# A change to a kernel

A Trainium2 kernel in raw Bass for eight cores. Each change is traced through the code before it is run; then its result is given, and at the end why.

## The inputs

From the reference program:

~~~python
kernel_name = 'mk_hybrid_d1_jaxref_1024_317c5b'
~~~

The reference program's inputs, by name, type and shape, before any split over the cores:

~~~text
L0_attn_a_x: float32 [8, 2048, 1024]
L0_attn_a_q_proj_weight: float32 [1024, 1024]
L0_attn_a_k_proj_weight: float32 [1024, 1024]
L0_attn_a_v_proj_weight: float32 [1024, 1024]
L0_attn_a_o_proj_weight: float32 [1024, 1024]
L0_attn_b_Wq: float32 [1024, 1024]
L0_attn_b_Wv: float32 [1024, 1024]
L0_attn_b_Wg: float32 [1024, 1024]
L0_attn_b_Wo: float32 [1024, 1024]
L0_attn_b_beta: float32 [16]
L0_attn_b_ln_gamma: float32 [1024]
L0_attn_b_ln_beta: float32 [1024]
L0_ffn_gw1: float32 [256, 1024]
L0_ffn_gb1: float32 [256]
L0_ffn_gw2: float32 [8, 256]
L0_ffn_gb2: float32 [8]
L0_ffn_qWm: float32 [1024, 1024]
L0_ffn_qU: float32 [8, 1024, 16]
L0_ffn_qS: float32 [8, 16]
L0_ffn_qV: float32 [8, 16, 1024]
L0_ffn_qb: float32 [1024]
L0_ffn_kWm: float32 [1024, 1024]
L0_ffn_kU: float32 [8, 1024, 16]
L0_ffn_kS: float32 [8, 16]
L0_ffn_kV: float32 [8, 16, 1024]
L0_ffn_kb: float32 [1024]
L0_ffn_vWm: float32 [1024, 1024]
L0_ffn_vU: float32 [8, 1024, 16]
L0_ffn_vS: float32 [8, 16]
L0_ffn_vV: float32 [8, 16, 1024]
L0_ffn_vb: float32 [1024]
L0_ffn_oWm: float32 [1024, 1024]
L0_ffn_oU: float32 [8, 1024, 16]
L0_ffn_oS: float32 [8, 16]
L0_ffn_oV: float32 [8, 16, 1024]
L0_ffn_ob: float32 [1024]
~~~

## The kernel

This version passes the check below. Parts that the changes do not touch are left out, as marked.

~~~python
import numpy as np
import ml_dtypes
import concourse.bass as bass
import concourse.mybir as mybir
from concourse.bass_utils import run_bass_kernel_spmd
F32 = mybir.dt.float32
BF16 = mybir.dt.bfloat16
AF = mybir.ActivationFunctionType
ALU = mybir.AluOpType
AX = mybir.AxisListType
D = 1024
T = 2048
ND = 8
NT = 16
NP = 8
DH = 64
CH = 512
QU = 256
EPS = 1e-5
ASCALE = float(DH) ** -0.5
NRING = 6
VW = 66
FFN = ("f1", "f2")
PREV = {"a": "x", "f1": "a", "b": "f1", "f2": "b"}
# ... lines 25 to 29 left out
SLOTS = {"a": 2, "f1": 2, "f2": 2}
PVBANKS = (6,)
FBANKS = {"a": (7, 4, 5), "f1": (7, 4, 5), "f2": (7, 4, 5)}
# ... lines 33 to 42 stand in the diff
def set_of(L, cc):
    return cc if L == "a" else cc // 2
def load_of(cc):
    return (0, 0, 1, 2)[cc]
def ev(*key):
    return ("e",) + key
class Job:
    def __init__(self, key, eng, dur, prio, pre):
        self.key, self.eng, self.dur, self.prio = key, eng, dur, prio
        self.pre = set(pre)
# ... lines 53 to 55 left out
        self.key, self.n, self.each, self.prio = key, n, each, prio
        self.pre = set(pre)
        self.step = step
# ... lines 59 to 61 left out
class Plan:
    def __init__(self):
        self.jobs, self.groups = {}, {}
        self.tiles, self.units = [], []
        self.order = {e: [] for e in ("PE", "ACT", "DVE", "POOL", "SP")}
# ... lines 67 to 70 left out
    def job(self, key, eng, dur, prio, pre=(), nbytes=0):
        assert key not in self.jobs, key
        j = Job(key, eng, dur, prio, [x for x in pre if x is not None])
        j.nbytes = nbytes
        self.jobs[key] = j
    def group(self, key, n, prio, pre, eng, dur, epre=(), each=C_MM, step=2, hold=()):
        g = Group(key, n, each, prio, [x for x in pre if x is not None], step,
                  [x for x in hold if x is not None])
        self.groups[key] = g
        self.job(ev(*key), eng, dur, prio - 1000, [key] + list(epre))
    def run(self):
        jobs, groups, tiles = self.jobs, self.groups, self.tiles
# ... lines 83 to 105 left out
        si = pi = 0
# ... lines 107 to 109 left out
        mode = "f"
# ... lines 111 to 122 left out
        for L in ("a", "f1", "f2"):
            for j, i in enumerate([i for i in range(nS) if tiles[i]["L"] == L]):
                slot[i] = j % SLOTS[L]
        def done_layer():
            return si > 0 and tiles[si]["L"] != tiles[si - 1]["L"]
# ... lines 128 to 131 left out
            ns = SLOTS[tiles[i]["L"]]
# ... lines 133 to 136 left out
        def pick_pe():
            nonlocal si, pi, att, mode, now
            if si < nS and not att and tile_ok(si):
                t = tiles[si]
                if si == 0 or tiles[si - 1]["L"] == t["L"] or ("E", si - 1) in done:
                    att = True
# ... lines 143 to 149 stand in the diff
                    self.order["PE"].append(("S", si, [self.user.get(2 * s), self.user.get(2 * s + 1)]))
                    self.user[2 * s] = self.user[2 * s + 1] = ("E", si)
                    k = ("S", si)
                    si += 1
                    return d, [k]
# ... lines 155 to 161 stand in the diff
                    pi += 1
                    return d, [k]
            best = None
# ... lines 165 to 180 left out
            mode = "f"
# ... lines 182 to 206 left out
                return FBANKS[tiles[min(si, nS - 1)]["L"] if si < nS and not done_layer() else tiles[si - 1]["L"]]
# ... lines 208 to 224 left out
        while len(done) < total:
            for e in free:
                if free[e]:
                    r = pick(e)
                    if r is not None:
                        free[e] = False
                        d, ks = r
# ... lines 232 to 254 left out
                if k[0] == "E" and tiles[k[1]]["end"]:
# ... lines 256 to 258 left out
    k, L = key[0], key[1]
# ... lines 260 to 268 left out
def build_plan():
    P = Plan()
    job, group = P.job, P.group
    def where(key):
        return "ACT" if on_act(key) else "DVE"
    units = []
    for L in ("a", "f1", "f2"):
# ... lines 276 to 284 left out
    pos = {u: UBASE[u[0]] + i % 64 for i, u in enumerate(units)}
    P.units = units
    P.uidx = uidx
    cpair = {}
    def lastu(L, p):
        return ("ue", uidx[(L, p, 7)])
    tiles = P.tiles
    P.utile = {}
    for u, (L, p, c) in enumerate(units):
        n = c + 1 if L == "a" else 8
        for m in range(n):
# ... lines 296 to 304 left out
            if m == 0:
                k = u - len(PVBANKS)
                if k >= 0:
                    ppre.append(("ue", k))
                if u in (64, 128):
# ... lines 310 to 336 stand in the diff
    sq_of = []
    def guard(L, x, p, s, prio):
        ks = []
        for cc in sets_of(L)[s]:
# ... lines 341 to 343 left out
            pre = [ev(x, L, p, cc)]
            if i >= 3:
                pre.append(sq_of[i - 3])
                P.sqbefore[("sq", L, x, p, cc)] = sq_of[i - 3]
# ... lines 348 to 354 stand in the diff
            pre += [ev("N", L, "K", p, s)] + ([("neg", L, p, s - 1)] if s else [])
        else:
# ... lines 357 to 363 stand in the diff
    for j in range(2):
        job(("wv", L, j), "POOL", 1.2, 0.2 if j == 0 else 0.3, [("wk", L, 1, 0)] if j else [], 2097152)
    job(("wo", L), "POOL", 1.2, 30, [ev("V", L, 7, 1)], 4194304)
    seq = [(s, p) for s in range(3) for p in range(NP)]
    for i, (s, p) in enumerate(seq):
        ccs = [[0, 1], [2], [3]]
        due = pos[(L, p, 2 * ccs[s][0])]
        for x in "kq":
            pre = []
            if i >= 2:
                s2, p2 = seq[i - 2]
                pre = [(x.upper(), L, p2, cc) for cc in ccs[s2]]
            job(("w" + x, L, p, s), "POOL", 1.2, due - 6 + (0.1 if i == 0 else 0), pre, 524288)
        for cc in ccs[s]:
# ... lines 378 to 384 stand in the diff
    for t in range(NT):
# ... lines 386 to 392 stand in the diff
        nx = NXO[L]
        for t in range(NT):
            d = due(t)
            pre = list(free0)
# ... lines 397 to 403 left out
            got = [("xl", L, t)]
            if L in FFN:
                job(("ob", L, t), "POOL", 2.4, d - 1, [("xl", L, t), ("obl", L)])
# ... lines 407 to 413 stand in the diff
            if L in ("a", "b"):
                job(("pr", L, t), "DVE", 1.25, d + 0.4, [ev("T", L, t)])
    out_proj("a", lambda t: (34 + 1.5 * t if t < 8 else 50 + 3 * (t - 8) if t < 12 else 63 + 0.02 * t), usedx, [("wo", "a")])
    rawseq = []
    for L in FFN:
        B = UBASE[L]
        prv = PREV[L]
        if L == "f1":
# ... lines 422 to 425 left out
            vfree = [lastu("a", 7)]
            wvfree = [[("V", "a", t, j) for t in range(NT)] for j in range(2)]
            wofree = [("O", "a", 15, 0), ("O", "a", 15, 1)]
            kt_hi = [lastu("a", p) for p in range(4, NP)]
            kt_lo = [lastu("a", p) for p in (0, 1)]
        else:
# ... lines 432 to 435 left out
            vfree = [("vone", L)]
            wvfree = [[("O", "f1", 15, 0), ("O", "f1", 15, 1)]] * 2
            wofree = [("O", "b", 15, 0), ("O", "b", 15, 1)]
# ... lines 439 to 459 left out
            job(("lu" + x, L), "DVE", 1.1, -2900 + i, [("g7", L), ("ru" + x, L)])
        for c in range(4):
            group(("XV", L, c), ND, B - 1 + 0.01 * c, xT(L, c) + [("vd", L)], "ACT", 0.8)
# ... lines 463 to 469 stand in the diff
        items = []
        for p in range(NP):
            items += [("K", p), ("Q", p)]
# ... lines 473 to 477 left out
        for it in items:
            kind, p = it
            r = len(rawseq)
            due = pos[(L, p, 0)] if kind in "KQ" else (pos[(L, p + 1, 0)] if p + 1 < NP else B + 47)
            if kind == "U":
                due = B + 4
            pre = list(misc_free)
# ... lines 485 to 488 left out
            if kind == "U":
                job(("luo", L), "DVE", 1.1, due, [name, ("g7", L)] + xnm_free)
                rawseq.append((name, [("luo", L)]))
# ... lines 492 to 498 stand in the diff
            x = kind
            for i in range(2):
# ... lines 501 to 507 stand in the diff
                if p <= 1:
                    epre = [("g2", L)]
                if p >= 5:
                    epre = allv
            for cc in range(4):
                ep = list(epre)
                if x == "Q" and p == 0 and cc <= 1:
                    ep = [("xs", prv, t) for t in range(12, 16)]
                d = due - 0.8 + 0.05 * cc
                if x == "Q":
                    d = (due if cc < 2 else pos[(L, p, 4)]) - 0.75 + 0.05 * (cc % 2)
# ... lines 519 to 525 stand in the diff
                guard(L, "K", p, s, pos[(L, p, 0)] - 0.4)
                guard(L, "Q", p, s, pos[(L, p, 4 * s)] - 0.35)
                neg(L, p, s, 0)
        job(("obl", L), "SP", 0.08, B + 40, allx, 524288)
        weo = [ev("EO", L, b, j) for b in range(ND) for j in range(2)]
# ... lines 531 to 536 stand in the diff
    job(("wo", "b"), "POOL", 1.2, B - 10, [("V", "f1", t, j) for t in range(NT) for j in range(2)], 4194304)
    att_end = lastu("f1", 7)
# ... lines 539 to 558 stand in the diff
        group(("bs", "b", c, 1), ND, b0 + 0.95, [("ysq", c, d) for d in range(ND)], "DVE", 0.5,
              epre=[("bst3", c - 1)] if c else [])
# ... lines 561 to 581 left out
    def wait_ge(self, sem, v):
        if v and v > self.seen.get(sem.name, 0):
            self.seen[sem.name] = v
            self.e.wait_ge(sem, v)
def build_program():
    nc = bass.Bass("TRN2", target_bir_lowering=False)
    P = build_plan()
    tiles, units = P.tiles, P.units
    dr = {}
    def din(name, shape, dtype=F32):
        dr[name] = nc.dram_tensor(name, shape, dtype, kind="ExternalInput")
# ... lines 593 to 618 left out
    dr["y"] = nc.dram_tensor("y", [T, D], F32, kind="ExternalOutput")
    dr["Xs"] = nc.dram_tensor("Xs", [T, D], F32, kind="Internal")
    def sb(name, shape, dt):
        return nc.alloc_sbuf_tensor(name, shape, dt)
    XA = sb("XA", [128, 16384], BF16)
    XB = sb("XB", [128, 16384], BF16)
    KT = sb("KT", [128, 16384], BF16)
# ... lines 626 to 630 left out
    WVT = {"a": W1, "f1": W1, "f2": W2}
    WOT = {"a": W2, "f1": W2, "b": W1, "f2": W1}
# ... lines 633 to 639 stand in the diff
    GB1, GB2 = CST[:, 16:18], CST[:, 18:26]
    FS = CST[:, 26:30]
    BETA, GAM, BET = CST[:, 30:38], CST[:, 38:46], CST[:, 46:54]
    PW = sb("PW", [128, 3], F32)
# ... lines 644 to 649 stand in the diff
    KMX = sb("KMX", [128, 64], F32)
    RC = sb("RC", [128, 8], F32)
# ... lines 652 to 659 left out
    WK = [mi(6), mi(7)]
    WQ = [mi(8), mi(9)]
    RAW = [mi(10, 2).bitcast(F32), mi(12, 2).bitcast(F32)]
    LVT = {"k": mi(14), "q": mi(15), "o": mi(18)}
    LU = {"k": mi(16), "q": mi(17), "o": mi(19)}
# ... lines 665 to 669 left out
    LUV = KT[:, 11264:12288]
# ... lines 671 to 675 left out
    BM = [mi(14 + i).bitcast(F32) for i in range(3)]
    Z1 = [mi(17 + i).bitcast(F32) for i in range(2)]
    ZW = mi(21).bitcast(F32)
# ... lines 679 to 691 left out
    def tdst(L, t):
        b = (t // 4) * 4096
        return ARE[ARENA[NEXT[L]][0]][:, b:b + 4096].rearrange(
            "p (a n) -> p a n", a=ND)[:, :, (t % 4) * 128:(t % 4 + 1) * 128]
# ... lines 696 to 701 stand in the diff
        if L in ("x", "a"):
            return mi(18 + t % 2)
# ... lines 704 to 727 left out
    number([k for k in P.order["DVE"] if k[0] == "e"])
    number([k for k in P.order["ACT"] if k[0] == "e"])
# ... lines 730 to 736 stand in the diff
    assert [k for k in P.order["ACT"] if k[0] == "E"] == [("E", i) for i in range(len(tiles))]
    nd = {}
    def landed(keys):
# ... lines 740 to 746 stand in the diff
    wslot = {}
    for i, (s, p) in enumerate(wseq):
# ... lines 749 to 753 left out
        nd[k] = 16 * (i // 2 + 1)
    for i, L in enumerate(("a", "f1", "f2")):
        for j in range(2):
            nd[("wv", L, j)] = 16 * (i + 1)
    for i, L in enumerate(FFN):
        for k in ("gl", "vd", "vb", "lvtk", "lvtq", "lvto", "ruv", "ruk", "ruq", "obl"):
            nd[(k, L)] = 16 * (i + 1)
    sem = nc.alloc_semaphore
# ... lines 762 to 776 stand in the diff
    dWV = [sem(f"d_wv{i}") for i in range(2)]
    dWO = [sem("d_woa"), sem("d_wob")]
    dGL, dVD, dVB, dOB = sem("d_gl"), sem("d_vd"), sem("d_vb"), sem("d_obl")
    dLV = {x: sem("d_lvt" + x) for x in "kqo"}
    dRU = {x: sem("d_ru" + x) for x in "vkq"}
    dBW = {x: sem("d_bw" + x) for x in "vqg"}
    dCI, dCO = sem("d_ident"), sem("d_const")
    NCO = 12
    def emptied(t, key):
        t.wait_ge(aE if on_act(key) else vE, n[ev(*key)])
    def xready(t, L, c):
        for tt in range(4 * c, 4 * c + 4):
            emptied(t, ("T", PREV[L], tt))
    fidx = {"f1": 0, "f2": 1}
    with nc.Block("main") as blk:
        @blk.tensor
        def _(t_):
# ... lines 794 to 905 left out
            for st in pe:
                k = st[0]
                if k == "F":
                    _, key, i0, i1, before = st
# ... lines 910 to 919 left out
                elif k == "S":
# ... lines 921 to 929 left out
                    for kb in range(2):
                        ks = KT[:, p * 2048 + (2 * c["m"] + kb) * 128:p * 2048 + (2 * c["m"] + kb + 1) * 128]
# ... lines 932 to 964 left out
                elif k == "g2":
# ... lines 966 to 968 left out
                    t.wait_ge(vU, P.uidx[("a" if L == "f1" else "f1", 7, 7)] + 1)
# ... lines 970 to 980 left out
                    ins.then_inc(tG, 1)
        @blk.scalar
# ... lines 983 to 991 stand in the diff
                    i = st[1]
                    c = tiles[i]
                    L, p = c["L"], c["p"]
                    s.wait_ge(gNG, n[("neg", L, p, set_of(L, c["c"] // 2))])
# ... lines 996 to 999 left out
                    s_.activation(RING[i % NRING], PSD[P.slot[i]][:], AF.Exp, bias=NEGC[:, nc_:nc_ + 1],
                                  scale=ASCALE if L == "a" else 1.0).then_inc(aX, 1)
                elif k == "e":
# ... lines 1003 to 1006 left out
                    if key[0] == "T":
                        src = o.bitcast(BF16).rearrange("p (a n) -> p a n", a=ND)
                        s_.copy(tdst(L, a[0]), src).then_inc(aE, 1)
# ... lines 1010 to 1012 left out
                    elif key[0] == "XV":
                        s_.copy(XVV[:, a[0] * CH:(a[0] + 1) * CH], o).then_inc(aE, 1)
                    elif key[0] == "bg":
                        c, d = a
                        if c >= 2:
                            s.wait_ge(gBA, n[("ba", c - 2, d)])
                        s_.activation(GT[c % 2][d], o, AF.Silu).then_inc(aE, 1)
                elif k == "ysq":
                    _, c, d = st
                    emptied(s, ("bq", "b", c, d))
# ... lines 1023 to 1028 stand in the diff
                    s_.activation(BM[1], BM[1], AF.Ln, bias=EPSC).then_inc(aSF, 1)
                    nself[0] += 1
                    s.wait_ge(aSF, nself[0])
                    s_.activation(BM[2], BM[1], AF.Exp, scale=-0.5).then_inc(aB2, 1)
                elif k == "g3":
                    L = st[1]
                    s.wait_ge(tG, 2 * fidx[L] + 1)
                    for i in range(2):
                        s_.activation(SM[:, 8 + i:9 + i], GB[:, i:i + 1], AF.Relu,
                                      bias=GB1[:, i:i + 1], scale=1.0 / T).then_inc(aG, 1)
                elif k == "g6":
                    L = st[1]
                    s.wait_ge(vG, 12 * fidx[L] + 4)
                    s_.activation(SM[:, 32:40], SM[:, 16:24], AF.Exp, bias=SM[:, 31:32]).then_inc(aG, 1)
        @blk.vector
        def _(v_):
# ... lines 1045 to 1048 left out
            def chain(ins):
                nself[0] += 1
                ins.then_inc(vSF, 1)
            def join():
                v.wait_ge(vSF, nself[0])
            def gchain(ins):
                ngate[0] += 1
                ins.then_inc(vG, 1)
            def gjoin():
# ... lines 1058 to 1063 stand in the diff
                    o = BK[P.groups[key].bank]
                    v.wait_ge(tF, n[key])
                    if kind == "T":
                        ins = v_.tensor_copy(tdst(L, a[0]), o.bitcast(BF16).rearrange("p (a n) -> p a n", a=ND))
                    elif kind == "V":
                        dst = vtile(a[0], a[1])[:, :, 0:DH]
                        src = o.rearrange("p (h n) -> p h n", n=DH)
                        if L in FFN:
                            v.wait_ge(dVB, nd[("vb", L)])
# ... lines 1073 to 1076 left out
                    elif kind == "K":
                        p, cc = a
                        dst = KT[:, p * 2048 + cc * CH:p * 2048 + (cc + 1) * CH]
                        if L in FFN:
                            if p <= 1:
                                v.wait_ge(tG, 2 * fidx[L] + 1)
                            elif p >= 5:
                                for tt in range(NT):
                                    for j in range(2):
# ... lines 1086 to 1091 stand in the diff
                        dst = ctx(L, p, cc * CH, CH)
                        if L in FFN:
                            if p == 0 and cc <= 1:
                                for tt in range(12, 16):
                                    v.wait_ge(dXS[tt % NXO[PREV[L]]], nd[("xs", PREV[L], tt)])
# ... lines 1097 to 1131 left out
                    elif kind == "bv":
# ... lines 1133 to 1136 left out
                        else:
                            v.wait_ge(vSF, car_at[d])
# ... lines 1139 to 1141 left out
                    elif kind == "bq":
# ... lines 1143 to 1145 left out
                            v.wait_ge(tF, n[("bs", "b", c - 2, 0)])
                        chain(v_.tensor_copy(CAR[:, d:d + 1], ST[d % 2][:, CH - 1:CH]))
                        car_at[d] = nself[0]
                        ins = v_.tensor_tensor(YB[c % 2][d], o, ST[d % 2], ALU.mult)
# ... lines 1150 to 1156 stand in the diff
                    u = st[1]
                    L, p, c = units[u]
                    nt = c + 1 if L == "a" else 8
# ... lines 1160 to 1164 left out
                    if u >= 2:
                        v.wait_ge(tF, n[("C", "", u - 2)])
                    v_.tensor_tensor(CTOK[u % 2].rearrange("p (g n) -> p g n", g=4), acc[:, :, 0:DH],
                                     rc.unsqueeze(2).broadcast_to([128, 4, DH]), ALU.mult).then_inc(vU, 1)
# ... lines 1169 to 1175 stand in the diff
                    x = xo(L, tt)
                    for j in range(2):
# ... lines 1178 to 1180 left out
                    v_.bn_aggr(MV[tt % 2][:], STT[tt % 2][:]).then_inc(vL1, 1)
                elif k == "ln2":
                    _, L, tt = st
                    v.wait_ge(vL1, n[("ln1", L, tt)])
                    v.wait_ge(gRS, n[("rs", L, tt)])
# ... lines 1186 to 1191 left out
                elif k == "pr":
                    _, L, tt = st
                    emptied(v, ("T", L, tt))
                    v_.reduce_sum(PRT[:, tt * 8:(tt + 1) * 8], tdst(L, tt), AX.X).then_inc(vPR, 1)
                elif k == "bst1":
# ... lines 1197 to 1203 left out
                    v_.tensor_sub(BM[1], BM[1], BM[2]).then_inc(vB1, 1)
                elif k == "bst3":
                    c = st[1]
                    v.wait_ge(aB2, c + 1)
                    v_.tensor_mul(BM[0], BM[0], BM[2]).then_inc(vB3, 1)
                elif k == "ba1":
                    _, c, d = st
                    v.wait_ge(aB2, c + 1)
                    pd_ = (c, d - 2) if d >= 2 else (c - 1, d + 6)
                    if pd_[0] >= 0:
                        v.wait_ge(gBA, n[("ba",) + pd_])
                    v_.scalar_tensor_tensor(Z1[d % 2], YB[c % 2][d], GAM[:, d:d + 1], BM[2],
                                            ALU.mult, ALU.mult).then_inc(vA1, 1)
# ... lines 1217 to 1224 stand in the diff
                        v.wait_ge(vPR, n[("pr", PREV[L], tt)])
                    gchain(v_.reduce_sum(SM[:, 0:8], PRT[:].rearrange("p (t a) -> p a t", a=8), AX.X))
                elif k == "g5":
# ... lines 1228 to 1251 left out
                elif k in ("luv", "luk", "luq"):
# ... lines 1253 to 1256 left out
                    dst = LUV if x == "v" else LU[x]
                    v_.tensor_scalar(dst, RU[x], SM[:, 60 + i:61 + i], None, ALU.mult).then_inc(vLU, 1)
                elif k == "luo":
# ... lines 1260 to 1265 left out
                    v_.tensor_scalar(LU["o"], RAW[rawslot[raw]], SM[:, 63:64], None,
                                     ALU.mult).then_inc(vLO, 1)
        @blk.gpsimd
        def _(g_):
            g = Eng(g_)
            nself = [0]
            def chain(ins):
                nself[0] += 1
                ins.then_inc(gSF, 1)
            def join():
                g.wait_ge(gSF, nself[0])
            def ones_columns():
# ... lines 1278 to 1288 stand in the diff
                    _, L, tt = st
                    g.wait_ge(vL1, n[("ln1", L, tt)])
                    chain(g_.tensor_scalar(RSD[tt % 2][:, 0:1], MV[tt % 2][:, 1:2], EPS, None, ALU.add))
                    join()
                    g_.tensor_tensor(RSD[tt % 2][:, 1:2], RSD[tt % 2][:, 0:1], MHALF,
                                     ALU.pow).then_inc(gRS, 1)
                elif k == "sq":
                    _, L, x, p, cc = st
# ... lines 1297 to 1301 left out
                    g_.tensor_mul(SQ[slot], src, src).then_inc(gSQ, 1)
                elif k == "neg":
                    _, L, p, s = st
# ... lines 1305 to 1325 left out
                    g_.tensor_scalar(NEGC[:, j:j + 1], NEGC[:, j:j + 1],
                                     -(ASCALE if L == "a" else 1.0), None, ALU.mult).then_inc(gNG, 1)
                elif k == "mk":
                    i = st[1]
                    g.wait_ge(aX, i + 1)
                    g.wait_ge(dCO, 16 * NCO)
                    r = RING[i % NRING].rearrange("p (h b n) -> p h b n", h=2, b=4)[:, :, 0:4:3, :]
                    g_.tensor_mul(r, r, TRI[:].unsqueeze(1).unsqueeze(1).broadcast_to([128, 2, 2, 128])
                                  ).then_inc(gMK, 1)
                elif k == "ob":
                    _, L, tt = st
# ... lines 1337 to 1350 stand in the diff
                    emptied(g, ("bg", "b", c, d))
                    if c == 0:
                        for tt in range(12, 16):
                            g.wait_ge(dXS[tt % NXO["f1"]], nd[("xs", "f1", tt)])
                    g_.tensor_mul(ctx("b", d, c * CH, CH), Z1[d % 2], GT[c % 2][d]).then_inc(gBA, 1)
                elif k == "vone":
                    for d in range(ND):
                        g.wait_ge(gBA, n[("ba", 3, d)])
                    ones_columns().then_inc(gVO, 1)
                elif k == "wv":
                    _, L, j = st
                    if L == "f1":
                        for tt in range(NT):
                            g.wait_ge(tF, n[("V", "a", tt, j)])
# ... lines 1365 to 1382 left out
                elif k in ("wk", "wq"):
                    _, L, p, s = st
# ... lines 1385 to 1389 left out
                    dst = (WK if k == "wk" else WQ)[i % 2]
# ... lines 1391 to 1398 left out
                elif k in ("lvtk", "lvtq", "lvto"):
# ... lines 1400 to 1403 left out
                    else:
                        for d in range(ND):
                            g.wait_ge(gBA, n[("ba", 3, d)])
# ... lines 1407 to 1409 left out
                    g_.dma_start(LVT[k[3]], dr["fVT" + k[3]][:]).then_inc(dLV[k[3]], 16)
                elif k == "bw":
                    x = st[1]
                    for p in ((7,) if x == "g" else range(4)):
                        g.wait_ge(vU, P.uidx[("f1", p, 7)] + 1)
                    g_.dma_start(BW["b" + x].rearrange("q (d j) -> q d j", d=ND),
                                 dr["bW" + x][:].rearrange("d q j -> q d j")).then_inc(dBW[x], 16)
# ... lines 1417 to 1428 stand in the diff
                for tt in range(NT):
                    for j in range(2):
                        q.wait_ge(tF, n[("V", L, tt, j)])
# ... lines 1432 to 1435 left out
            p_.dma_start(IDENTB[:], dr["IDENTB"][:]).then_inc(dCI, 16)
            for st in P.order["SP"]:
                k = st[0]
                if k == "xl":
# ... lines 1440 to 1447 stand in the diff
                        elif L == "a":
                            for p in range(NP):
                                for cc in range(2):
                                    for x in "KQ":
                                        q.wait_ge(tF, n[(x, L, p, cc)])
                            for t2 in range(8):
                                for j in range(2):
                                    q.wait_ge(tF, n[("V", L, t2, j)])
# ... lines 1456 to 1460 left out
                        if tt >= nx:
                            q.wait_ge(dXS[tt % nx], nd[("xs", L, tt - nx)])
                            if L != "f2":
                                q.wait_ge(vL2, n[("ln2", L, tt - nx)])
# ... lines 1465 to 1474 stand in the diff
                        emptied(q, ("O", L, tt, j))
                    p_.dma_start(dr[DST[L]][tt * 128:(tt + 1) * 128, :], xo(L, tt)
                                 ).then_inc(dXS[tt % NXO[L]], 16)
                elif k == "gl":
# ... lines 1479 to 1481 left out
                    else:
                        q.wait_ge(tF, n[("bv", "b", 3, 7)])
                    p_.dma_start(GW1, dr["gw1"][:]).then_inc(dGL, 16)
# ... lines 1485 to 1499 left out
                elif k == "raw":
                    _, L, kind, p = st
# ... lines 1502 to 1508 left out
                    if i >= 2:
                        _, L2, kind2, p2 = P.rawseq[i - 2]
# ... lines 1511 to 1525 left out
def host_inputs(inp):
# ... lines 1527 to 1556 left out
    d["gb2"] = c(np.tile(a("L0_ffn_gb2").reshape(1, 8), (128, 1)))
# ... lines 1558 to 1573 left out
~~~

## The check

Each version is built for the chip and then run in the instruction-level simulator with its race detector on. The run must end, and the outputs must be finite and agree with the reference within bounds. A version can fail by a data race, a semaphore race, a deadlock, NaN or inf, wrong values, a read of memory that it has not written, or a refusal by the build. The simulator fills memory that was never written with NaN and refuses most reads of bytes that still belong to an earlier tile.

## Change 1, to the kernel above

~~~diff
--- before.py
+++ after.py
@@ -33,10 +33,9 @@
 NXO = {"x": 4, "a": 4, "f1": 4, "b": 4, "f2": 4}
 UBASE = {"a": 0, "f1": 64, "b": 128, "f2": 192}
 C_MM = 0.217
-C_SWITCH = 0.1
-C_S = 0.24
-C_PV = 0.32
-C_OPEN = 0.12
+C_SWITCH = 0.095
+C_S = 0.216
+C_PV = 0.262
 LAT = {"PE": 0.12, "ACT": 0.1, "DVE": 0.08, "POOL": 0.1, "SP": 0.05}
 def sets_of(L):
     return [[0], [1], [2], [3]] if L == "a" else [[0, 1], [2, 3]]
@@ -143,7 +142,7 @@
             if att and si < nS and tile_ok(si) and slot_free(si):
                 full = sum(1 for j in range(max(0, si - 3), si) if ("E", j) not in done)
                 two = si + 1 < nS and tile_ok(si + 1) and slot_free(si + 1)
-                if mode == "s" or two or full <= 1 or tiles[si]["last"]:
+                if mode == "s" or two or full <= (0 if tiles[si]["L"] == "a" and tiles[si]["c"] < 6 else 1):
                     d = C_S + (C_SWITCH if mode != "s" else 0)
                     mode = "s"
                     s = slot[si]
@@ -155,7 +154,7 @@
             if pi < si and ("S", pi) in done:
                 t = tiles[pi]
                 if all(k in done for k in t["ppre"]):
-                    d = C_PV + (C_SWITCH if mode == "s" else 0) + (C_OPEN if t["first"] else 0)
+                    d = C_PV + (C_SWITCH if mode == "s" else 0)
                     mode = "f"
                     self.order["PE"].append(("PV", pi))
                     k = ("PV", pi)
@@ -310,27 +309,27 @@
                     ppre.append(("g5", L))
             tiles.append(dict(L=L, p=p, c=c, m=m, u=u, first=m == 0, last=m == n - 1, diag=diag,
                               spre=spre, ppre=ppre, end=(u in (63, 127, 191) and m == n - 1)))
-            job(("E", i), "ACT", 1.05, -2000 + i * 1e-3,
+            job(("E", i), "ACT", 0.997, -2000 + i * 1e-3,
                 [("S", i), ("neg", L, p, set_of(L, c // 2))] + ([("PV", i - NRING)] if i >= NRING else []))
             if diag:
-                job(("mk", i), "POOL", 1.05, -2000, [("E", i)])
+                job(("mk", i), "POOL", 1.2, -2000, [("E", i)])
             if m == n - 1:
-                job(("ue", u), "DVE", 1.0, -2000,
+                job(("ue", u), "DVE", 0.72, -2000,
                     [("PV", i)] + ([("C", "", u - 2)] if u >= 2 else []))
-                group(("C", "", u), 2, -500 + pos[(L, p, c)] * 1e-3, [("ue", u)], "DVE", 0.36, each=0.08)
+                group(("C", "", u), 2, -500 + pos[(L, p, c)] * 1e-3, [("ue", u)], "DVE", 0.3, each=0.055)
     def ctx_ready(L, t):
         return [ev("C", "", uidx[(L, p, t // 2)]) for p in range(NP)]
     def norm(L, t, prio, pre):
         two = [("ln2", L, t - 2)] if t >= 2 else [("ln2", PREV[L], 14 + t)] if L != "x" else []
-        job(("ln1", L, t), "DVE", 1.65, prio - 0.02, pre + two)
-        job(("rs", L, t), "POOL", 0.3, prio - 1000, [("ln1", L, t)])
-        job(("ln2", L, t), "DVE", 0.88, prio - 0.03,
+        job(("ln1", L, t), "DVE", 1.7, prio - 0.02, pre + two)
+        job(("rs", L, t), "POOL", 0.85, prio - 1000, [("ln1", L, t)])
+        job(("ln2", L, t), "DVE", 1.2 if L in FFN else 0.95, prio - 0.03,
             [("rs", L, t)] + ([("T", L, t - 2)] if t >= 2 else [("T", "x", 14 + t)] if L == "a" else []))
         e = where(("T", L, t))
-        group(("T", L, t), ND, prio, [("ln2", L, t)], e, 1.0 if e == "ACT" else 0.72, each=0.055, step=8)
+        group(("T", L, t), ND, prio, [("ln2", L, t)], e, 1.02 if e == "ACT" else 0.7, each=0.055, step=8)
     for t in range(NT):
         due = pos[("a", 0, t // 2)] - 0.4 + 0.01 * (t % 2)
-        job(("xl", "x", t), "SP", 0.08, due, [("ln2", "x", t - 4)] if t >= 4 else [], 524288)
+        job(("xl", "x", t), "SP", 0.08, due, [("ln2", "x", t - 8 if t < 12 else t - 4)] if t >= 8 else [("ln1", "x", t - 4)] if t >= 4 else [], 524288)
         norm("x", t, due, [("xl", "x", t)])
     sqn = [0]
     P.sqslot, P.sqbefore = {}, {}
@@ -348,7 +347,7 @@
             job(("sq", L, x, p, cc), "POOL", 1.05, prio, pre)
             sq_of.append(("N", L, x, p, s))
             ks.append(("sq", L, x, p, cc))
-        group(("N", L, x, p, s), len(ks), prio, ks, "DVE", 0.66)
+        group(("N", L, x, p, s), len(ks), prio, ks, "DVE", 0.7)
     def neg(L, p, s, prio):
         pre = [ev("N", L, "Q", p, s)]
         if L == "a":
@@ -357,7 +356,7 @@
             pre += [ev("N", L, "K", p, z) for z in (0, 1)]
             if s == 1:
                 pre.append(("neg", L, p, 0))
-        job(("neg", L, p, s), "POOL", 1.2, -1500, pre)
+        job(("neg", L, p, s), "POOL", 1.35, -1500, pre)
     def xT(L, c):
         return [ev("T", PREV[L], t) for t in range(4 * c, 4 * c + 4)]
     L = "a"
@@ -378,7 +377,8 @@
             d = pos[(L, p, 2 * cc)]
             for x in "KQ":
                 group((x, L, p, cc), ND, d - 0.3 + (0.01 if x == "Q" else 0),
-                      xT(L, cc) + [("w" + x.lower(), L, p, s)], "DVE", 0.72)
+                      xT(L, cc) + [("w" + x.lower(), L, p, s)], "DVE", 0.7,
+                      epre=[("ln2", "x", t) for t in range(4, 8)] if x == "K" and p >= 4 else [])
             for x in "KQ":
                 guard(L, x, p, cc, d - 0.2)
             neg(L, p, cc, d)
@@ -386,7 +386,7 @@
         for j in range(2):
             group(("V", L, t, j), ND, pos[(L, 4 * j, t // 2)] - 0.25 + 0.01 * (t % 2),
                   [ev("T", "x", t), ("wv", L, j)], where(("V", L, t, j)),
-                  0.85 if where(("V", L, t, j)) == "ACT" else 0.72)
+                  0.6 if where(("V", L, t, j)) == "ACT" else 0.72)
     usedx = [(x, L, p, cc) for x in "KQ" for p in range(NP) for cc in (0, 1)]
     usedx += [("V", L, t, j) for t in range(8) for j in range(2)]
     def out_proj(L, due, free0, w, dst_first=()):
@@ -407,7 +407,7 @@
                 got = [("ob", L, t)]
             c = ctx_ready(L, t) if L != "b" else [("ba", t // 4, dd) for dd in range(ND)]
             for j in range(2):
-                group(("O", L, t, j), ND, d + 0.01 * j, c + list(w) + got, "DVE", 0.74)
+                group(("O", L, t, j), ND, d + 0.01 * j, c + list(w) + got, "DVE", 0.7)
             job(("xs", L, t), "SP", 0.08, d - 5, [ev("O", L, t, j) for j in range(2)], 524288)
             if L != "f2":
                 norm(L, t, d + 0.5, [ev("O", L, t, j) for j in range(2)])
@@ -463,7 +463,7 @@
         for t in range(NT):
             for j in range(2):
                 group(("V", L, t, j), ND + 1, (B - 0.9 if j == 0 else B + 6 * 4 - 3) + 0.01 * t,
-                      [ev("T", prv, t), ("wv", L, j)] + vfree, "DVE", 0.74,
+                      [ev("T", prv, t), ("wv", L, j)] + vfree, "DVE", 0.7,
                       epre=[("vb", L)], hold=[ev("XV", L, t // 4), ("luv", L)])
         allv = [ev("V", L, t, j) for t in range(NT) for j in range(2)]
         allx = [("V", L, t, j) for t in range(NT) for j in range(2)] + [("XV", L, c) for c in range(4)]
@@ -492,7 +492,7 @@
                 continue
             if kind == "O":
                 for j in range(2):
-                    group(("EO", L, p, j), 1, due + 0.1, [("luo", L), ("lvto", L)] + wofree, "DVE", 0.74,
+                    group(("EO", L, p, j), 1, due + 0.1, [("luo", L), ("lvto", L)] + wofree, "DVE", 0.7,
                           epre=[name])
                 rawseq.append((name, [ev("EO", L, p, j) for j in range(2)]))
                 continue
@@ -501,7 +501,7 @@
                 pre = [("lvt" + x.lower(), L), ("lu" + x.lower(), L)]
                 if p >= 2:
                     pre += [(x, L, p - 2, cc) for cc in range(4)]
-                group(("E" + x, L, p, i), 4, due - 1.5, pre, "DVE", 0.74, epre=[name], each=0.06, step=4)
+                group(("E" + x, L, p, i), 4, due - 1.5, pre, "DVE", 0.7, epre=[name], each=0.06, step=4)
             rawseq.append((name, [ev("E" + x, L, p, i) for i in range(2)]))
             epre = []
             if x == "K":
@@ -519,7 +519,7 @@
                 if p == 0:
                     d = B - 0.95 + 0.005 * cc
                 group((x, L, p, cc), ND, d,
-                      xT(L, cc) + [ev("E" + x, L, p, i) for i in range(2)], "DVE", 0.74, epre=ep)
+                      xT(L, cc) + [ev("E" + x, L, p, i) for i in range(2)], "DVE", 0.7, epre=ep)
                 allx.append((x, L, p, cc))
         for p in range(NP):
             for s in range(2):
@@ -531,6 +531,8 @@
         out_proj(L, lambda t, B=B: B + (48 + 1.1 * t if t < 12 else 63 + 0.02 * t), allx, weo)
     P.rawseq = [r[0] for r in rawseq]
     B = UBASE["b"]
+    job(("ngam",), "DVE", 0.1, 20, [ev("V", "a", 8, 0)])
+    job(("lam",), "ACT", 1.5, 0, [lastu("f1", 7)])
     job(("bw", "v"), "POOL", 1.2, B - 9, [lastu("f1", p) for p in range(4)], 4194304)
     job(("bw", "q"), "POOL", 1.2, B - 8, [lastu("f1", p) for p in range(4)], 4194304)
     job(("bw", "g"), "POOL", 1.2, B - 7, [lastu("f1", 7)], 4194304)
@@ -539,20 +541,20 @@
     for c in range(4):
         b0 = B + 8 * c
         for d in range(ND):
-            group(("bv", "b", c, d), ND, b0 + 0.1 * d, xT("b", c) + [("bw", "v"), att_end], "DVE", 0.95,
-                  epre=[ev("bq", "b", c, d - 2) if d >= 2 else (ev("bq", "b", c - 1, d + 6) if c else None),
+            group(("bv", "b", c, d), ND, b0 + 0.1 * d, xT("b", c) + [("bw", "v"), att_end], "DVE", 1.28,
+                  epre=[("lam",), ev("bq", "b", c, d - 2) if d >= 2 else (ev("bq", "b", c - 1, d + 6) if c else None),
                         ev("bq", "b", c - 1, d) if c else None])
             group(("bq", "b", c, d), ND, b0 + 0.1 * d + 0.05, xT("b", c) + [("bw", "q"), att_end], "DVE", 0.8,
                   epre=[ev("bv", "b", c, d)] + ([("ba", c - 2, d)] if c >= 2 else []))
             job(("ysq", c, d), "ACT", 0.7, b0, [ev("bq", "b", c, d)] + ([("bs", "b", c - 1, 1)] if c else []))
             group(("bg", "b", c, d), ND, b0 + 3 + 0.1 * d, xT("b", c) + [("bw", "g")], "ACT", 0.75,
                   epre=[("ba", c - 2, d)] if c >= 2 else [])
-            job(("bw1", c, d), "POOL", 0.9, b0 + 0.1 * d,
+            job(("bw1", c, d), "ACT", 0.64, b0 + 0.1 * d,
                 [("bst3", c), ("ba2", c, d - 1) if d else (("ba2", c - 1, 7) if c else None)])
-            job(("ba1", c, d), "DVE", 0.8, b0 + 4 + 0.1 * d,
+            job(("ba1", c, d), "DVE", 0.97, b0 + 4 + 0.1 * d,
                 [("bst2", c)] + [("ba", c, d - 2) if d >= 2 else (("ba", c - 1, d + 6) if c else None)])
-            job(("ba2", c, d), "DVE", 0.75, b0 + 4 + 0.1 * d, [("ba1", c, d), ("bw1", c, d)])
-            job(("ba", c, d), "POOL", 1.0, b0 + 0.1 * d,
+            job(("ba2", c, d), "DVE", 0.69, b0 + 4 + 0.1 * d, [("ba1", c, d), ("bw1", c, d)])
+            job(("ba", c, d), "POOL", 1.23, b0 + 0.1 * d,
                 [("ba2", c, d), ev("bg", "b", c, d)] + ([("xs", "f1", t) for t in range(12, 16)] if c == 0 else []))
         group(("bs", "b", c, 0), ND, b0 + 0.9, [ev("bq", "b", c, d) for d in range(ND)], "DVE", 0.5,
               epre=[("ba", c - 1, 7)] if c else [])
@@ -633,7 +635,6 @@
     IDENTB = sb("IDENTBs", [128, 128], BF16)
     ONES = sb("ONESs", [128, 128], BF16)
     TRI = sb("TRIs", [128, 128], BF16)
-    ZERO = sb("ZEROs", [128, 8], BF16)
     SELP = sb("SELPs", [128, 8], F32)
     CST = sb("CST", [128, 54], F32)
     FBQ, FBK = CST[:, 0:8], CST[:, 8:16]
@@ -644,6 +645,7 @@
     HALF, MHALF, EPSC = PW[:, 0:1], PW[:, 1:2], PW[:, 2:3]
     GW2 = sb("GW2s", [128, 16], F32)
     LAM = sb("LAM", [128, 8], F32)
+    NGAM = sb("NGAM", [128, 8], F32)
     CAR = sb("CAR", [128, 8], F32)
     SM = sb("SM", [128, 96], F32)
     NEGC = sb("NEGC", [128, 64], F32)
@@ -696,6 +698,8 @@
     def xo(L, t):
         s_ = t % NXO[L]
         if L == "x":
+            if 4 <= t < 8:
+                return KT[:, 8192 + 2048 * s_:8192 + 2048 * (s_ + 1)].bitcast(F32)
             return mi(10 + 2 * s_, 2).bitcast(F32)
         return ARE[ARENA[L][0]][:, s_ * 2048:(s_ + 1) * 2048].bitcast(F32)
     def xn(L, t):
@@ -730,7 +734,7 @@
     for e, kind in (("DVE", "ln1"), ("DVE", "ln2"), ("DVE", "pr"), ("DVE", "ba2"), ("DVE", "ba1"),
                     ("DVE", "bst1"), ("DVE", "bst3"), ("ACT", "bst2"), ("ACT", "ysq"),
                     ("POOL", "rs"), ("POOL", "sq"), ("POOL", "mk"), ("POOL", "neg"), ("POOL", "ob"),
-                    ("POOL", "bw1"), ("POOL", "ba")):
+                    ("ACT", "bw1"), ("POOL", "ba")):
         number([k for k in P.order[e] if k[0] == kind])
     number([k for k in P.order["DVE"] if k[0] in ("luv", "luk", "luq")])
     assert [k for k in P.order["DVE"] if k[0] == "ue"] == [("ue", u) for u in range(len(units))]
@@ -740,7 +744,8 @@
         for i, k in enumerate(keys):
             nd[k] = 16 * (i + 1)
     for s_ in range(4):
-        landed([k for k in P.order["SP"] if k[0] == "xl" and k[1] == "x" and k[2] % 4 == s_])
+        landed([k for k in P.order["SP"] if k[0] == "xl" and k[1] == "x" and k[2] % 8 == s_])
+        landed([k for k in P.order["SP"] if k[0] == "xl" and k[1] == "x" and k[2] % 8 == s_ + 4])
         landed([k for k in P.order["SP"] if k[0] == "xl" and k[1] != "x" and k[2] % NXO[k[1]] == s_])
         landed([k for k in P.order["SP"] if k[0] == "xs" and k[2] % NXO[k[1]] == s_])
     wseq = [(s, p) for s in range(3) for p in range(NP)]
@@ -762,15 +767,16 @@
     tF, tS, tP, tG = sem("t_group"), sem("t_score"), sem("t_pv"), sem("t_gate")
     vE, vU, vL1, vL2, vPR = sem("v_empty"), sem("v_unit"), sem("v_ln1"), sem("v_ln2"), sem("v_pool")
     vG, vLU, vLO, vB1, vB3 = (sem("v_gate"), sem("v_lu"), sem("v_luo"), sem("v_bst1"), sem("v_bst3"))
-    vA1, vA2, vSF = sem("v_ba1"), sem("v_ba2"), sem("v_self")
+    vA1, vA2, vSF, vNG = sem("v_ba1"), sem("v_ba2"), sem("v_self"), sem("v_ngam")
+    aBW = sem("s_bw1")
     aX, aE, aG, aYQ, aB2, aLM, aSF = (sem("s_exp"), sem("s_empty"), sem("s_gate"), sem("s_ysq"),
                                       sem("s_bst2"), sem("s_lam"), sem("s_self"))
-    gRS, gSQ, gMK, gNG, gOB, gBW, gBA, gZO, gSF, gVO = (
-        sem("g_rstd"), sem("g_sq"), sem("g_mask"), sem("g_neg"), sem("g_ob"), sem("g_bw1"),
-        sem("g_ba"), sem("g_zero"), sem("g_self"), sem("g_vone"))
+    gRS, gSQ, gMK, gNG, gOB, gBA, gZO, gSF, gVO = (
+        sem("g_rstd"), sem("g_sq"), sem("g_mask"), sem("g_neg"), sem("g_ob"), sem("g_ba"),
+        sem("g_zero"), sem("g_self"), sem("g_vone"))
     dXL = [sem(f"d_xl{i}") for i in range(4)]
     dXS = [sem(f"d_xs{i}") for i in range(4)]
-    dXX = [sem(f"d_xx{i}") for i in range(4)]
+    dXX = [sem(f"d_xx{i}") for i in range(8)]
     dRW = [sem(f"d_raw{i}") for i in range(2)]
     dWK = [sem(f"d_wk{i}") for i in range(2)]
     dWQ = [sem(f"d_wq{i}") for i in range(2)]
@@ -983,9 +989,11 @@
         def _(s_):
             s = Eng(s_)
             nself = [0]
-            s.wait_ge(dCO, 16 * NCO)
+            for dst, name in ((ONES[:], "ONES"), (TRI[:], "TRI"), (SELP[:], "SELP"), (FBQ, "fbq"),
+                              (FBK, "fbk"), (GB1, "gb1"), (GB2, "gb2"), (FS, "fS"), (BETA, "bbeta"),
+                              (GAM, "bgam"), (BET, "bbet"), (GW2[:], "gw2")):
+                s_.dma_start(dst, dr[name][:]).then_inc(dCO, 16)
             s.wait_ge(gZO, 1)
-            s_.activation(LAM[:], BETA, AF.Sigmoid).then_inc(aLM, 1)
             for st in P.order["ACT"]:
                 k = st[0]
                 if k == "E":
@@ -1023,6 +1031,18 @@
                     if c >= 1:
                         s.wait_ge(tF, n[("bs", "b", c - 1, 1)])
                     s_.activation(YQ[d], YB[c % 2][d], AF.Square).then_inc(aYQ, 1)
+                elif k == "lam":
+                    s.wait_ge(dCO, 16 * NCO)
+                    s_.activation(LAM[:], BETA, AF.Sigmoid).then_inc(aLM, 1)
+                elif k == "bw1":
+                    _, c, d = st
+                    s.wait_ge(vB3, c + 1)
+                    s.wait_ge(vNG, 1)
+                    pd_ = (c, d - 1) if d else (c - 1, 7)
+                    if pd_[0] >= 0:
+                        s.wait_ge(vA2, n[("ba2",) + pd_])
+                    s_.activation(ZW, BM[0], AF.Identity, bias=BET[:, d:d + 1],
+                                  scale=NGAM[:, d:d + 1]).then_inc(aBW, 1)
                 elif k == "bst2":
                     c = st[1]
                     s.wait_ge(vB1, c + 1)
@@ -1058,6 +1078,9 @@
                 v.wait_ge(vG, ngate[0])
             for st in P.order["DVE"]:
                 k = st[0]
+                if k == "ngam":
+                    v.wait_ge(dCO, 16 * NCO)
+                    v_.tensor_scalar(NGAM[:], GAM, -1.0, None, ALU.mult).then_inc(vNG, 1)
                 if k == "e":
                     key = st[1:]
                     kind, L, a = key[0], key[1], key[2:]
@@ -1086,6 +1109,9 @@
                                         emptied(v, ("V", L, tt, j))
                             ins = v_.tensor_scalar(dst, o, FBK[:, p:p + 1], None, ALU.add)
                         else:
+                            if p >= 4:
+                                for tt in range(4, 8):
+                                    v.wait_ge(vL2, n[("ln2", "x", tt)])
                             ins = v_.tensor_copy(dst, o)
                     elif kind == "Q":
                         p, cc = a
@@ -1150,7 +1176,7 @@
                     elif kind == "bs":
                         c, w = a
                         if c >= 1:
-                            v.wait_ge(gBW, n[("bw1", c - 1, 7)])
+                            v.wait_ge(aBW, n[("bw1", c - 1, 7)])
                         ins = v_.tensor_scalar(BM[w], o, 1.0 / D, None, ALU.mult)
                     ins.then_inc(vE, 1)
                 elif k == "ue":
@@ -1169,7 +1195,7 @@
                 elif k == "ln1":
                     _, L, tt = st
                     if L == "x":
-                        v.wait_ge(dXX[tt % 4], nd[("xl", L, tt)])
+                        v.wait_ge(dXX[tt % 8], nd[("xl", L, tt)])
                     else:
                         for j in range(2):
                             emptied(v, ("O", L, tt, j))
@@ -1217,8 +1243,8 @@
                 elif k == "ba2":
                     _, c, d = st
                     v.wait_ge(vA1, n[("ba1", c, d)])
-                    v.wait_ge(gBW, n[("bw1", c, d)])
-                    v_.tensor_sub(Z1[d % 2], Z1[d % 2], ZW).then_inc(vA2, 1)
+                    v.wait_ge(aBW, n[("bw1", c, d)])
+                    v_.tensor_add(Z1[d % 2], Z1[d % 2], ZW).then_inc(vA2, 1)
                 elif k == "g1":
                     L = st[1]
                     for tt in range(NT):
@@ -1278,11 +1304,8 @@
                 return g_.memset(VT[:].rearrange("p (h n) -> p h n", n=VW)[:, :, DH:DH + 1], 1.0)
             g_.memset(HALF, 0.5)
             g_.memset(MHALF, -0.5)
-            g_.memset(EPSC, EPS)
             ones_columns()
-            chain(g_.memset(ZERO[:], 0.0))
-            join()
-            g_.tensor_copy(SM[:, 95:96], HALF).then_inc(gZO, 1)
+            g_.memset(EPSC, EPS).then_inc(gZO, 1)
             for st in P.order["POOL"]:
                 k = st[0]
                 if k == "rs":
@@ -1337,14 +1360,6 @@
                     g.wait_ge(dXL[tt % NXO[L]], nd[("xl", L, tt)])
                     g.wait_ge(dOB, nd[("obl", L)])
                     g_.tensor_add(xo(L, tt), xo(L, tt), obias(L)).then_inc(gOB, 1)
-                elif k == "bw1":
-                    _, c, d = st
-                    g.wait_ge(vB3, c + 1)
-                    pd_ = (c, d - 1) if d else (c - 1, 7)
-                    if pd_[0] >= 0:
-                        g.wait_ge(vA2, n[("ba2",) + pd_])
-                    g_.tensor_scalar(ZW, BM[0], GAM[:, d:d + 1], BET[:, d:d + 1],
-                                     ALU.mult, ALU.subtract).then_inc(gBW, 1)
                 elif k == "ba":
                     _, c, d = st
                     g.wait_ge(vA2, n[("ba2", c, d)])
@@ -1417,12 +1432,6 @@
         @blk.sync
         def _(p_):
             q = Eng(p_)
-            first = [0]
-            def constants():
-                for dst, name in ((ONES[:], "ONES"), (TRI[:], "TRI"), (SELP[:], "SELP"), (FBQ, "fbq"),
-                                  (FBK, "fbk"), (GB1, "gb1"), (GB2, "gb2"), (FS, "fS"), (BETA, "bbeta"),
-                                  (GAM, "bgam"), (BET, "bbet"), (GW2[:], "gw2")):
-                    p_.dma_start(dst, dr[name][:]).then_inc(dCO, 16)
             def projections_over(q, L):
                 for c in range(4):
                     q.wait_ge(tF, n[("XV", L, c)])
@@ -1440,8 +1449,10 @@
                     _, L, tt = st
                     nx = NXO[L]
                     if L == "x":
-                        if tt >= nx:
-                            q.wait_ge(vL2, n[("ln2", L, tt - nx)])
+                        if tt >= 8:
+                            q.wait_ge(vL2, n[("ln2", L, tt - 8 if tt < 12 else tt - 4)])
+                        elif tt >= 4:
+                            q.wait_ge(vL1, n[("ln1", L, tt - 4)])
                     else:
                         if L in FFN:
                             projections_over(q, L)
@@ -1465,10 +1476,7 @@
                         if L != "a":
                             q.wait_ge(dXS[tt % NXO[PREV[L]]], nd[("xs", PREV[L], tt)])
                     p_.dma_start(xo(L, tt), dr[SRC[L]][tt * 128:(tt + 1) * 128, :]
-                                 ).then_inc((dXX if L == "x" else dXL)[tt % nx], 16)
-                    first[0] += 1
-                    if first[0] == 4:
-                        constants()
+                                 ).then_inc(dXX[tt % 8] if L == "x" else dXL[tt % nx], 16)
                 elif k == "xs":
                     _, L, tt = st
                     for j in range(2):
~~~

### Trace

**Step 1. Inventory, in diff order.**
- Cost constants `C_SWITCH`, `C_S`, `C_PV`; `C_OPEN` is dropped.
- `pick_pe`: the condition for taking the next S tile.
- Durations of E, mk, ue, C, ln1, rs, ln2, T, N, neg and others: plan order only.
- `xl` of "x": new preconditions; tiles 4 to 7 move to KT columns 8192 to 16383; `dXX` grows from 4 to 8 semaphores.
- K evacuation of "a", p >= 4: waits for ln2 of x tiles 4 to 7.
- New jobs `ngam` (DVE) and `lam` (ACT); new buffer `NGAM`, semaphore `vNG`.
- `bw1` moves from POOL to ACT, `gBW` becomes `aBW`, ZW changes sign, `ba2` adds.
- `ZERO`, its memset, its join and the SM column 95 copy go; `gZO` sits on the EPSC memset.
- Constants load from the ACT queue at the start instead of from SP.

**Step 2. S selection.** Can `full <= 0` starve S? `full` counts the previous three tiles whose E is not done. An E needs its S, its neg and PV(i-6), none of which needs a later S; when they finish, `full` is 0 and the branch opens. Losing the `last` clause only delays. Durations cannot break correctness by themselves, because run-time waits are computed from the resulting order.

**Step 3. x tile buffers.** Tile 4: `8192 + 2048*0` to 10239, 2048 bf16, hence 1024 fp32, 4096 bytes. Tile 7: 14336 to 16383, exactly the end of KT. Tiles 0 to 3 and 8 to 15 stay in `mi(10 + 2*s_, 2)`.
- Tile 8 reuses tile 0's buffer and waits `ln2` of 0; tile 11 that of 3.
- Tile 12 reuses tile 8's and waits `ln2` of `tt - 4` = 8; tile 15 that of 11.
- Tiles 4 to 7 wait `ln1` of 0 to 3, only a throttle, since KT is untouched there so far in the printed lines.
Plan preconditions and SP waits agree in all three ranges.

**Step 4. dXX counts.** The Trainium skill's DMA page warns that two DMAs in flight on one semaphore can satisfy a wait early. Tiles t and t+8 share `dXX[t % 8]`, with values 16 and 32. Tile 8 is issued after ln2 of 0, and DVE ran ln1 of 0 only after `dXX[0] >= 16`. Tile 12 shares with tile 4 but waits ln2 of 8: is tile 4 known to have landed? `two` puts ln1(8) after ln2(6), and ln1(6) after ln2(4), all in DVE's stream, whose ln1(4) waited for `dXX[4] >= 16`. So at most one load is in flight per semaphore. `landed` is called for `s_` and for `s_ + 4`, so all sixteen keys get a number.

**Step 5. KT overwritten by K.** K for p = 4 starts at column 8192, p = 7 ends at 16383: exactly the four borrowed tiles. The evacuation waits `vL2` for ln2 of 4, 5, 6, 7 before the write; ln2 is the last reader of x. For p <= 3 the columns end at 8191. Scores read KT only after the evacuation.

Could banks deadlock? The plan makes the evacuation of a K group of p >= 4 wait for ln2(7), and ln2(7) needs T(5), which needs a bank. Three such K groups in banks 7, 4, 5 before ln2(7) would block it. The weight ring has two slots, and p = 4 comes after four pairs of 512 KiB loads; x loads 4 to 7 are released already by ln1(0..3), and their norms fill DVE time before that. The selection code is left out, so a small doubt remains, with nothing printed pointing to a block.

**Step 6. ngam.** DVE waits `dCO` for 16*12 = 192, reads GAM, writes NGAM, increments `vNG`. `if k == "ngam"` is followed by a new `if k == "e"` chain, in which the string matches no printed branch. The plan does not list it under `bw1`; is it too late? Its priority is 20 and its precondition lies in layer "a", so it precedes DVE work of priority 34 and up; `bw1` is at 128 and more. ACT waits `vNG >= 1`.

**Step 7. bw1 and ba2.** Before: ZW = BM0*gam - bet, Z1 - ZW. Now ACT's Identity gives BM0*(-gam) + bet, and Z1 + ZW: the same value. Scale and bias are [128,1] fp32 SBUF operands, which the ScalarE page allows.
- First, c=0 d=0: waits `vB3 >= 1`, no `vA2`.
- c=0 d=1: waits ba2(0,0), so the single ZW is free.
- c=3 d=7: waits ba2(3,6).
`ba2` waits `aBW`; `bs` of c >= 1 waits `aBW` for bw1(c-1,7) before BM[w] is rewritten. `bw1` is now numbered on ACT, so the indices fit. Removed POOL waits were `vB3` and `vA2`; both moved along. Earlier users of ZW's bytes are ordered through DVE's chain behind `vB3`.

**Step 8. lam.** BETA is read after the `dCO` wait. The LAM reader is the bv evacuation; its plan has `("lam",)`. Its wait lies in omitted lines. Would DVE wait for `aLM` at its start, a deadlock now that lam follows lastu("f1", 7)? The four omitted lines at 1045 to 1048 must define `v`, `nself`, `ngate` and `car_at`, which fills them.

**Step 9. ACT without the opening dCO wait.** g3 reads GB1 on ACT with no `dCO` wait, and lam comes after g3 of f1. Question: a race? g3 waits `tG` from g2, and g2 waits `vU` for unit ("a",7,7). That unit's PVs follow masked tiles, and `mk` waits `dCO >= 192`. The mask-to-PV wait is in omitted lines, but PV must read masked probabilities. So GB1 has landed. BET in bw1 is behind lam and `vNG` as well. `g6` reads no constant.

**Step 10. POOL start.** The ZERO chain and join used to complete the memsets before use. Does rs read MHALF unordered? rs does `chain(tensor_scalar)` then `join()`: the later instruction's completion, on an engine that is FIFO per core, covers the memsets, as the old join did. EPSC carries `gZO`, which ACT awaits before its stream. SM column 95 has no printed reader.

**Step 11. Dropped names.** `ZERO`, `gBW`, `first` and `C_OPEN` have no remaining printed use; PE lines 794 to 964 are largely unseen and nothing is concluded from them. Constants leave the ACT queue before its first wait, so `dCO` cannot block. Four more `dXX` and one `vNG` stay below the 256 semaphores on the core, of which some are reserved; NGAM replaces ZERO with 16 more bytes per partition.

**Step 12. Weighing.** The riskiest new access is the load of x tiles 4 to 7 into KT; `v.wait_ge(vL2, n[("ln2", "x", tt)])` closes it. The next, GB1 in g3, closes through `mk`'s `dCO` wait. No fault follows from the printed lines; the remaining doubts are a bank cycle in the plan and an unseen use of a removed name. The forecast is that the version passes.

Verdict before the run: it passes the check (chance of passing: 82 in 100).

### Result

The version deadlocked.

~~~text
DeadlockException: Deadlock detected!
simulate(): machine quiescent with 5 timeline(s) still parked — deadlock:
  Core 0: DVE waits for ACT, ACT waits for DVE.
  Core 0: DVE is stuck at I-30954 (EventSemaphore, just before kernel.py:1180): s_bw1 (Sem118) is 6 and must be >= 8. ACT I-26866 (Activation, kernel.py:1044) would add 1, but comes 1 instruction after I-26865, where ACT is stuck; 25 more instructions would add to it.
  Core 0: ACT is stuck at I-26865 (EventSemaphore, just before kernel.py:1044): v_ba2 (Sem115) is 5 and must be >= 6. DVE I-30957 (TensorTensor, kernel.py:1247) would add 1, but comes 3 instructions after I-30954, where DVE is stuck; 26 more instructions would add to it.
  Core 0: PE is stuck at I-14807 (EventSemaphore, just before kernel.py:905): v_empty (Sem104) is 590 and must be >= 591. DVE I-30955 (TensorScalarPtr, kernel.py:1180) would add 1, but comes 1 instruction after I-30954, where DVE is stuck; 341 more instructions would add to it.
  Core 0: SP is stuck at I-34405 (EventSemaphore, just before kernel.py:1478): t_group (Sem100) is 630 and must be >= 631. PE I-14815 (Matmult, kernel.py:905) would add 1, but comes 8 instructions after I-14807, where PE is stuck; 377 more instructions would add to it.
  Core 0: PL is stuck at I-33551 (EventSemaphore, just before kernel.py:1370): v_ba2 (Sem115) is 5 and must be >= 6. DVE I-30957 (TensorTensor, kernel.py:1247) would add 1, but comes 3 instructions after I-30954, where DVE is stuck; 26 more instructions would add to it.
~~~

## Trying a fix

DVE is parked before the `bs` evacuation of line 1180 on `s_bw1` 6 of 8, which is `aBW` waiting for bw1(0,7), so c is 1. ACT is parked before bw1(0,6) on `v_ba2` 5 of 6, which is ba2(0,5), and that stands after the parked DVE wait. PE, SP and POOL follow.

The plan gives w = 0 the precondition `("ba", c - 1, 7)`, which stands behind bw1(c-1,7). For w = 1 it asks only `("bst3", c - 1)`, so the parked evacuation is w = 1. The run-time wait ignores w. That gap is old; the new durations and the move of `bw1` to ACT set off an order that meets it.

`bw1` reads `BM[0]` only. `BM[1]` is last read by ACT before `aB2`, awaited by bst3. The wait must apply to w = 0 alone. A plan precondition would instead hold a bank longer.

~~~diff
--- before.py
+++ after.py
@@ -1176,5 +1176,5 @@
                     elif kind == "bs":
                         c, w = a
-                        if c >= 1:
+                        if c >= 1 and w == 0:
                             v.wait_ge(aBW, n[("bw1", c - 1, 7)])
                         ins = v_.tensor_scalar(BM[w], o, 1.0 / D, None, ALU.mult)
~~~

The w = 1 evacuation no longer waits for bw1(0,7), so DVE reaches ba2(0,5) and ACT continues. The planned order stays as it is. Overwriting `BM[1]` is safe once bst3(c-1) has awaited `aB2`, and the w = 0 wait still protects `BM[0]`. The risks are an unprinted reader of `BM[1]` and a later fault in layer "b" or "f2" that the deadlock hid; both look smaller than the chance of a clean run. Chance of passing: 85 in 100.

The patched version passed the check.

The run confirms that the deadlock is gone and that the check finds no second fault behind it; the patched version was not run on a chip. The patch cures the fault: the wait dropped for w = 1 guarded nothing that `bw1` reads, and `BM[0]` keeps its wait. It gives up no part of the change and adds no order. What set the order off was not tested singly, since the order is not printed.

## Why change 1 failed

The rule comes from the code: an in-order engine that waits at run time for work that the plan does not place ahead of that wait can deadlock, and here the wait was stronger than the plan's edge. No printed edge protected the lines before the change; likely the order that its old durations and engine produced did.

A chip would hang too (not run): the Trainium skill's TensorE page calls the ACT and DVE queues strict FIFO.

The trace in hindsight. Step 7 went wrong. It recorded that "`bs` of c >= 1 waits `aBW` for bw1(c-1,7)" as a protection for BM[w], and never asked whether the plan places bw1(c-1,7), and the ba2 jobs it needs, ahead of that evacuation. The two printed `epre` lists answer it. Step 6 met a gap of the same kind, the `vNG` wait of `bw1` with no plan edge from `ngam`, and answered it by priority; a priority is no edge, though here the wait did not block.

Step 2 is false where it says durations "cannot break correctness by themselves, because run-time waits are computed from the resulting order". The wait values follow the numbering, but this wait has no matching edge, so a new order can invert it.

Step 12 looked for deadlock only among PE banks. Its "No fault follows from the printed lines" is false too, and so is its forecast: the wait and the `epre` list that fails to match it are both printed. The trace named no definite second fault, and the patched version showed none.

To carry over. When a change moves a job to another engine or alters the durations behind a planned order, compare each run-time wait with the job's plan preconditions: a wait on work that the plan does not place earlier can deadlock in-order engines.
